# A change to a kernel

A Trainium2 kernel in raw Bass. Each change is traced through the code before it is run; then its result is given, and at the end why.

## The inputs

From the reference program:

~~~python
kernel_name = 'mk_gnn_preln_d1_gnn_r32_480b9d'
_drawn_inputs = setup_inputs
def setup_inputs(seed: int=0):
    np.random.seed(seed)
    _w = jnp.asarray
    def _rec_inputs():
        import jax
        import jax.numpy as jnp
        _gk = jax.random.key(seed)
        x = -0.000202 + 1 * jax.random.normal(jax.random.fold_in(_gk, 1), (50000, 128), jnp.float32)
        src = jax.random.randint(jax.random.fold_in(_gk, 2), (50000,), 0, 50000, jnp.int32)
        dst = jax.random.randint(jax.random.fold_in(_gk, 3), (50000,), 0, 50000, jnp.int32)
        _o = jnp.argsort(dst, stable=True)
        src = src[_o]
        dst = dst[_o]
        edge_type_32 = jax.random.randint(jax.random.fold_in(_gk, 12), (50000,), 0, 32, jnp.int32)
        edge_weight1 = jax.random.uniform(jax.random.fold_in(_gk, 13), (50000, 1), jnp.float32, 0.0, 0.999998)
        return (x, src, dst, edge_type_32, edge_weight1)
    x, src, dst, edge_type_32, edge_weight1 = _rec_inputs()
    def _L0_gnn_setup():
        import jax, jax.numpy as jnp
        import numpy as np
        N, E, D, F, R, B = (50000, 50000, 128, 128, 32, 8)
        key = jax.random.key(seed)
        ks = jax.random.split(key, 9)
        h = jax.random.normal(ks[0], (N, D), dtype=jnp.float32)
        src = jax.random.randint(ks[1], (E,), 0, N, dtype=jnp.int32)
        dst = jax.random.randint(ks[2], (E,), 0, N, dtype=jnp.int32)
        etype = jax.random.randint(ks[3], (E,), 0, R, dtype=jnp.int32)
        norm = jax.random.uniform(ks[4], (E, 1), dtype=jnp.float32)
        weight = jax.random.normal(ks[5], (B, D, F), dtype=jnp.float32) * (2.0 / (D + F)) ** 0.5
        w_comp = jax.random.normal(ks[6], (R, B), dtype=jnp.float32) * (2.0 / (R + B)) ** 0.5
        loop_weight = jax.random.normal(ks[7], (D, F), dtype=jnp.float32) * (2.0 / (D + F)) ** 0.5
        h_bias = jnp.zeros((F,), dtype=jnp.float32)
        return {'h': h, 'src': src, 'dst': dst, 'etype': etype, 'norm': norm, 'weight': weight, 'w_comp': w_comp, 'loop_weight': loop_weight, 'h_bias': h_bias}
    _L0_gnn_all = _L0_gnn_setup()
    _L0_gnn_in = {k: v for k, v in _L0_gnn_all.items() if k in ('weight', 'w_comp', 'loop_weight', 'h_bias')}
    del _L0_gnn_all
    return {'x': x, 'src': src, 'dst': dst, 'edge_type_32': edge_type_32, 'edge_weight1': edge_weight1, 'L0_gnn_weight': _L0_gnn_in['weight'], 'L0_gnn_w_comp': _L0_gnn_in['w_comp'], 'L0_gnn_loop_weight': _L0_gnn_in['loop_weight'], 'L0_gnn_h_bias': _L0_gnn_in['h_bias']}
def setup_inputs(seed=0):
    import zlib
    import numpy as np
    out = dict(_drawn_inputs(seed))
    spreads = {'L0_gnn_h_bias': (0.0, 0.1)}
    factors = {}
    for name, (base, spread) in spreads.items():
        noise = np.random.default_rng([zlib.crc32(name.encode()), seed]).standard_normal(out[name].shape)
        drawn = base * np.exp(spread * noise) if base else spread * noise
        out[name] = jnp.asarray(drawn.astype(out[name].dtype))
    for name, factor in factors.items():
        out[name] = (out[name] * factor).astype(out[name].dtype)
    return out
~~~

## The kernel

This version passes the check below. Parts that the changes do not touch are left out, as marked.

~~~python
from contextlib import ExitStack
import numpy as np
import concourse.bass as bass
from concourse import mybir
ALU = mybir.AluOpType
ACT = mybir.ActivationFunctionType
F32 = mybir.dt.float32
BF16 = mybir.dt.bfloat16
F16 = mybir.dt.float16
I32 = mybir.dt.int32
AX_X = mybir.AxisListType.X
P = 128
G = 4
RING = 3
TYPES = 7
EPS = 1e-5
HALVES = 2
FIRST = 8
DV = 2
NRING = 4
XRING = 8
SRING = 6
HRING = 2
HALF = P // 2
SEG_P = 104
AHEAD = 2
X_AT = 2
SEG_AT = 2
REL_AT = 6
STATS_AT = 2
STD_AT = 3
RELU_AT = 4
TURN_AT = 5
SUMS_AT = 6
OUT_AT = 5
MODE_STORE = 52
SPAN = 8
CROWD_STEP = 48
ORDER_FROM = 20
ORDER_EVERY = 3
ORDER_STEPS = 9
def sweep(eng, count, step, ring=RING, peel=5, first=0):
    for g in range(first, count):
        step(g, g // ring, g % ring)
def hold(eng, passed):
    eng.sem_inc(passed, 1)
def round_before(n, q, k=1, ring=RING):
    return n + (q - k) // ring
def round_after(n, q, ring=RING):
    return n + (q + 1) // ring
def beyond(g, n):
    return isinstance(g, int) and g >= n
def is_before(g, n):
    return isinstance(g, int) and g < n
def tiles_of(edges):
    return -(-edges // (P * G)) * G
def pad_node(nodes):
    return -(-nodes // P) * P
def build_layer(nc, x, src, dst_cols, dst, dst_next, type_rows, norm, dst_far, weight, mix_weight, loop_weight, bias, out):
    N, D = x.shape
    NT = src.shape[1]
    NG = NT // G
    EP = NT * P
    B = weight.shape[0]
    R = mix_weight.shape[0] // G
    F = loop_weight.shape[1]
    NW = -(-N // P)
    LAST = N - (NW - 1) * P
    NGW = -(-NW // G)
    SEG = SEG_P * HALVES
    FRONT = P
    BINS = NGW * G + SPAN
    STEPS = NGW + SUMS_AT
    DST_PAD = pad_node(N)
    NODES = FRONT + EP + P
    DUMMY = NODES + (NW + 1) * P
    ROWS = DUMMY + P
    C = F + 1
    assert D == P and F == P and R * G == P and 2 * G * P <= 1024 and B == 8
    assert SEG_P < FRONT and DST_PAD == NW * P and BINS <= 511 and NG > MODE_STORE > CROWD_STEP > ORDER_FROM + ORDER_EVERY * ORDER_STEPS and FIRST == 2 * G and NGW == NG
    msgs = nc.dram_tensor("msgs", [ROWS, C], F32, kind="Internal").ap()
    mode = nc.dram_tensor("mode", [1, 1], I32, kind="Internal").ap()
    ctx = ExitStack()
    with ctx:
        def sb(name, shape, dt=F32):
            return ctx.enter_context(nc.sbuf_tensor(name, shape, dt))
        def psum(name, shape, dt=F32):
            return ctx.enter_context(nc.psum_tensor(name, shape, dt))
        def sem(name):
            return ctx.enter_context(nc.semaphore(name))
# ... lines 91 to 101 left out
        w_all = sb("w_all", [P, B, F])
        w_loop = sb("w_loop", [P, F])
        w_mix = sb("w_mix", [P, G * B])
        src_all = sb("src_all", [P, NT], I32)
# ... lines 106 to 141 left out
        xg = sb("xg", [P, RING, G, D])
# ... lines 143 to 146 left out
        std = sb("std", [P, RING, G])
        h = sb("h", [P, RING, G, D])
        hT = sb("hT", [P, RING, G, P])
        idx = sb("idx", [P, RING, G], I32)
        hotT = sb("hotT", [P, RING, P])
        rstd = sb("rstd", [P, RING, G])
        gain = sb("gain", [P, RING, G])
        mix = sb("mix", [P, RING, G, B])
        z = sb("z", [P, RING, 3, F])
        u = sb("u", [P, RING, F])
        sum_a = sb("sum_a", [P, RING, F])
        sum_b = sb("sum_b", [P, RING, F])
        msg = sb("msg", [P, RING, G, C])
        xw = sb("xw", [P, XRING, G, D])
        nstats = sb("nstats", [P, NRING, G, 6])
# ... lines 162 to 180 left out
        y_ps = [psum(f"y_ps{b}", [P, B // 2, F]) for b in range(5)]
        win_ps = psum("win_ps", [P, G, F])
        hT_ps = psum("hT_ps", [P, G, P])
        mix_ps = psum("mix_ps", [P, 512])
        def product(t, base):
            high = base >= B // 2
            return y_ps[(2 * t + (0 if high else 1)) % 5][:, base % (B // 2), :]
        s_iotas = sem("s_iotas")
        passed = {e: sem(f"passed_{e}") for e in ("sp", "pool", "act", "pe", "dve")}
        s_step = sem("s_step")
# ... lines 191 to 217 left out
        s_start = sem("s_start")
        s_mode = sem("s_mode")
        s_table = sem("s_table")
        s_idx = sem("s_idx")
        s_gather = [sem(f"s_gather{i}") for i in range(RING * G)]
        s_bn = sem("s_bn")
        s_mean = sem("s_mean")
# ... lines 225 to 232 left out
        s_mix_ps = sem("s_mix_ps")
        s_hT = sem("s_hT")
        s_hT_sb = sem("s_hT_sb")
        s_y_high = sem("s_y_high")
        s_y = sem("s_y")
        s_z_high = sem("s_z_high")
        s_z = sem("s_z")
        s_u = sem("s_u")
        s_a = sem("s_a")
        s_b = sem("s_b")
        s_msg = sem("s_msg")
        s_dst_col = sem("s_dst_col")
        s_stored = [sem(f"s_stored{q}") for q in range(RING)]
# ... lines 246 to 269 left out
        n_x = [sem(f"n_x{q}") for q in range(XRING)]
# ... lines 271 to 282 left out
        n_res = sem("n_res")
        n_out = [sem(f"n_out{q}") for q in range(NRING)]
        X_WIN = x[0:(NW - 1) * P, :].rearrange("(w p) d -> p w d", p=P)
        OUT_WIN = out[0:(NW - 1) * P, :].rearrange("(w p) d -> p w d", p=P)
        LAST_FULL = NW - 1 - (NGW - 1) * G
        def node_group(g, at):
            return g - at if 0 <= g - at < NGW else None
        def windows_of(k):
            return G if k < NGW - 1 else LAST_FULL + 1
        def x_loads(k):
            return 1 if k < NGW - 1 else 1 + (LAST_FULL > 0)
        block = ctx.enter_context(nc.Block())
        @block.sync
        def _(sp):
            def load_types(c):
                if c >= 2:
                    sp.wait_ge(s_hot, (c - 1) * TYPES)
                groups = min(TYPES, NG - c * TYPES)
                load_type_rows(c % 2, 2 if c == 0 else 0, groups, c * TYPES, s_types[c % 2])
            def load_type_rows(half, lo, hi, g, done):
                for j in range(G):
                    sp.dma_start(type_bc[R * j:R * j + R, half, lo:hi, :],
                                 type_rows[j:j + 1, g + lo:g + hi, :].to_broadcast([R, hi - lo, P])).then_inc(done, 16)
# ... lines 306 to 332 left out
                             ones[SEG_P:SEG_P + 1, :].unsqueeze(1).to_broadcast([1, HRING * G, P])).then_inc(s_loop, 16)
                sp.wait_ge(s_front, 1)
                sp.dma_start(msgs[0:FRONT, :], cz[:, :]).then_inc(s_front_st, 16)
            def load_windows(k):
                windows, q = windows_of(k), k % SRING
                if k == 0:
                    sp.wait_ge(s_start, 1)
                    sp.wait_ge(s_front_st, 16)
                last = min(k + AHEAD, NG) - 1
                for g in range(max(0, last - RING + 1) if k == 0 or last == NG - 1 else last, last + 1):
                    sp.wait_ge(s_stored[g % RING], 16 * (g // RING + 1))
                if k >= SRING:
                    sp.wait_ge(n_y, k - SRING + 1)
                _, rows = nc.values_load_multi_w_load_instructions(
                    row_tab[0:1, bass.ds(k * G, windows)], (mybir.EngineType.SP,), min_val=0, max_val=ROWS - SEG,
                    skip_runtime_bounds_check_because="a window's row is clamped to the rows of the edges")
                for j, row in enumerate(rows):
                    sp.dma_start(seg[0:SEG_P, q, j, :, :],
                                 msgs[bass.ds(row, SEG), :].rearrange("(c p) f -> p c f", c=HALVES)
                                 ).then_inc(n_seg[q], 16)
            def store_results(k):
                r = k % NRING
                sp.wait_ge(n_res, k + 1)
                if k < NGW - 1:
                    sp.dma_start(OUT_WIN[:, k * G:(k + 1) * G, :], res[:, r, :, :]).then_inc(n_out[r], 16)
                else:
                    if LAST_FULL:
                        sp.dma_start(OUT_WIN[:, k * G:k * G + LAST_FULL, :], res[:, r, 0:LAST_FULL, :]).then_inc(n_out[r], 16)
                    sp.dma_start(out[(NW - 1) * P:N, :], res[0:LAST, r, LAST_FULL, :]).then_inc(n_out[r], 16)
            for g in range(NGW + OUT_AT):
                if node_group(g, SEG_AT) is not None:
                    load_windows(g - SEG_AT)
                if g < NG:
                    store_messages(g, g // RING, g % RING)
# ... lines 367 to 375 left out
            with sp.If(compact > 0):
# ... lines 377 to 407 left out
                sp.dma_start(out[(NW - 1) * P:N, :], res[0:LAST, 0, LAST_FULL, :]).then_inc(f_out, 16)
                sp.wait_ge(f_out, 16 * (NGW - 1 + x_loads(g)))
        @block.gpsimd
        def _(pool):
            nc.gpsimd.iota(iota_i[:, :], [[1, P]], base=0, channel_multiplier=0).then_inc(s_iotas, 1)
            nc.gpsimd.iota(part_i[:, :], [[0, 1]], base=0, channel_multiplier=1).then_inc(s_iotas, 1)
            nc.gpsimd.iota(win_i[:, :], [[P, BINS]], base=0, channel_multiplier=0).then_inc(s_iotas, 1)
            pool.wait_ge(s_src_first, 16)
            def add_pair(t, r):
                pool.wait_ge(s_z, t + 1)
                nc.gpsimd.tensor_tensor(u[:, r, :], z[:, r, 0, :], z[:, r, 1, :], ALU.add).then_inc(s_u, 1)
            def dst_column(g, n, q):
                if not is_before(g, RING):
                    pool.wait_ge(s_stored[q], n * 16)
                nc.gpsimd.tensor_copy(msg[:, q, :, F:C], dst_c[:, bass.ds(g * G, G)].unsqueeze(2)).then_inc(s_dst_col, 1)
            def gains(g, q):
                if g == 0:
                    pool.wait_ge(s_norm_first, 16)
                if g == 2:
                    pool.wait_ge(s_norm, 16)
                pool.wait_ge(s_rstd, g + 1)
                if not is_before(g, RING):
                    pool.wait_ge(s_mix, g - (RING - 1))
                nc.gpsimd.tensor_tensor(gain[:, q, :], norm_all[:, bass.ds(g * G, G)], rstd[:, q, :],
                                        ALU.mult).then_inc(s_gain, 1)
            def relative(k):
                r, q, windows = k % NRING, k % SRING, windows_of(k)
                pool.wait_ge(n_seg[q], k // SRING * (16 * G) + 16 * windows)
                if k >= NRING:
                    pool.wait_ge(n_pick, k - (NRING - 1))
                nc.gpsimd.tensor_tensor(rel[:, r, 0:windows, :], seg[0:SEG_P, q, 0:windows, :, F],
                                        half_off[0:SEG_P, k * G:k * G + windows, :],
                                        ALU.subtract).then_inc(n_rel, 1)
            def load_x(k):
                q = k % XRING
                if k >= XRING:
                    pool.wait_ge(n_res, k - XRING + 1)
                if k < NGW - 1:
                    pool.dma_start(xw[:, q, :, :], X_WIN[:, k * G:(k + 1) * G, :]).then_inc(n_x[q], 16)
                else:
                    if LAST_FULL:
                        pool.dma_start(xw[:, q, 0:LAST_FULL, :], X_WIN[:, k * G:k * G + LAST_FULL, :]).then_inc(n_x[q], 16)
                    pool.dma_start(xw[0:LAST, q, LAST_FULL, :], x[(NW - 1) * P:N, :]).then_inc(n_x[q], 16)
            def gathers(g, n, q):
                if not beyond(g, NG):
                    if g == FIRST // G:
                        pool.wait_ge(s_src, 16)
                    if not is_before(g, RING):
                        pool.wait_ge(s_gather[q * G + G - 1], n * 16)
                    nc.gpsimd.tensor_copy(idx[:, q, :], src_all[:, bass.ds(g * G, G)]).then_inc(s_idx, 1)
                    pool.wait_ge(s_idx, g + 1)
                    if not is_before(g, RING):
                        pool.wait_ge(s_relu, g * G - (RING - 1) * G)
                if g == 2:
                    gains(0, 0)
                for j in range(G):
                    if g == 2 and j == G - 1:
                        add_pair(0, 0)
                    if not beyond(g, NG):
                        nc.gpsimd.indirect_dma_start(
                            xg[:, q, j, :], None, x, bass.IndirectOffsetOnAxis(ap=idx[:, q, j:j + 1], axis=0)
                        ).then_inc(s_gather[q * G + j], 16)
                    if j == (0 if g == 3 else 2) and 3 <= g < NG + 2:
                        gains(g - 2, (q - 2) % RING)
                    if g == 3 and j < G - 1:
                        add_pair(j + 1, (j + 1) % RING)
                    if 4 <= g < NG + 3:
                        add_pair(g * G + (j - 3 * G), (q * G + j) % RING)
                if 2 <= g < NG + 2:
                    if is_before(g, 3):
                        pool.wait_ge(s_dst_c, 16)
                    dst_column(g - 2, round_before(n, q, 2), (q - 2) % RING)
                if node_group(g, X_AT) is not None:
                    load_x(g - X_AT)
                if node_group(g, REL_AT) is not None:
                    relative(g - REL_AT)
            sweep(pool, NGW + REL_AT, gathers)
            pool.wait_ge(s_table, 16)
            compact = pool.value_load(mode, min_val=0, max_val=1)
            with pool.If(compact > 0):
                pool.wait_ge(c_zero_st, (NW + 3) * 16)
                with pool.Fori(0, NT) as t:
                    pool.wait_ge(c_idx, t + 1)
# ... lines 491 to 499 left out
        def _(act):
            def scale_bases(g, q, j):
                t, r = g * G + j, (q * G + j) % RING
                if j == 0:
                    act.wait_ge(s_mix, g + 1)
                if not is_before(g, 1) or j >= RING:
                    act.wait_ge(s_a, g * (2 * G) + 2 * (j - RING + 1))
                act.wait_ge(s_y_high, t + 1)
                nc.scalar.activation(z[:, r, 2, :], product(t, B // 2), ACT.Copy,
                                     scale=mix[:, q, j, B // 2:B // 2 + 1]).then_inc(s_z_high, 1)
                act.wait_ge(s_y, t + 1)
                for b in range(2):
                    ins = nc.scalar.activation(z[:, r, b, :], product(t, b), ACT.Copy, scale=mix[:, q, j, b:b + 1])
                ins.then_inc(s_z, 1)
            def group_means(g, n, q):
                if not is_before(g, RING):
                    act.wait_ge(s_hT, g - (RING - 1))
                    act.wait_ge(s_std, g - (RING - 1))
                    act.wait_ge(s_relu, g * G - (RING - 1) * G)
                for j in range(DV, G):
                    act.wait_ge(s_gather[q * G + j], n * 16 + 16)
                    nc.scalar.activation(h[:, q, j, :], xg[:, q, j, :], ACT.Copy, scale=-1.0 / D,
                                         accum_out=neg_mean[:, q, j:j + 1]).then_inc(s_mean_act, 1)
            def group_squares(g, q):
                for j in range(DV, G):
                    act.wait_ge(s_mean_act, (g - 1) * (G - DV) + (j - DV + 1))
                    nc.scalar.activation(h[:, q, j, :], xg[:, q, j, :], ACT.Square, bias=neg_mean[:, q, j:j + 1],
                                         accum_out=squares[:, q, j - DV:j - DV + 1]).then_inc(s_squares, 1)
# ... lines 528 to 543 left out
            def window_hT(k):
                act.wait_ge(n_hT, k + 1)
                if k >= HRING:
                    act.wait_ge(n_y, k - (HRING - 1))
                nc.scalar.activation(hwT[:, k % HRING, :, :], hT_ps[:, :, :], ACT.Copy).then_inc(n_hT_sb, 1)
            def step(g, n, q):
                here = g < NG
                def mixing(j):
                    if 1 <= g <= NG:
                        scale_bases(g - 1, (q - 1) % RING, j)
                def normalised(tiles):
                    for j in tiles:
                        nc.scalar.activation(h[:, q, j, :], xg[:, q, j, :], ACT.Relu,
                                             bias=neg_mean[:, q, j:j + 1]).then_inc(s_relu, 1)
                def window(j):
                    k = node_group(g, RELU_AT)
                    if k is not None and j < windows_of(k):
                        window_relu(k, j)
                mixing(0)
                if here:
                    act.wait_ge(s_mean, g + 1)
                    act.wait_ge(s_squares, g * (G - DV))
                    if not is_before(g, RING):
                        act.wait_ge(s_hT, g - (RING - 1))
                    normalised(range(0, G // 2))
                    if not is_before(g, RING):
                        act.wait_ge(s_rstd, g - (RING - 1))
                    nc.scalar.activation(std[:, q, 0:DV], mv[:, q, :, 1], ACT.Sqrt, bias=eps_col[:, 0:1])
                    nc.scalar.activation(std[:, q, DV:G], squares[:, q, :], ACT.Sqrt, bias=eps_col[:, 0:1],
                                         scale=1.0 / D).then_inc(s_std, 1)
                if node_group(g, STD_AT) is not None:
                    window_std(g - STD_AT)
                window(0)
                mixing(1)
                if here:
                    normalised(range(G // 2, G))
                if node_group(g, TURN_AT) is not None:
                    window_hT(g - TURN_AT)
                window(1)
                mixing(2)
                if here:
                    act.wait_ge(s_hT, g + 1)
                    if not is_before(g, RING):
                        act.wait_ge(s_y, g * G - (RING - 1) * G)
                    nc.scalar.activation(hT[:, q, :, :], hT_ps[:, :, :], ACT.Copy).then_inc(s_hT_sb, 1)
                window(2)
                if not beyond(g, NG - 1):
                    group_means(g + 1, round_after(n, q), (q + 1) % RING)
                mixing(3)
                if not beyond(g, NG - 1):
                    group_squares(g + 1, (q + 1) % RING)
                window(3)
# ... lines 596 to 601 left out
            def sign(k):
                nc.scalar.activation(signs[:, k, :], dst_f[:, :], ACT.Sign, bias=limits[:, k:k + 1], scale=-1.0,
                                     accum_out=below_sum[:, k:k + 1]).then_inc(s_below, 1)
            def first_relu(j):
                nc.scalar.activation(h[:, 0, j, :], xg[:, 0, j, :], ACT.Relu, bias=neg_mean[:, 0, j:j + 1]).then_inc(s_relu, 1)
# ... lines 607 to 639 left out
        def _(pe):
# ... lines 641 to 647 left out
                if half == 1:
                    mm.then_inc(s_hist, 1)
            pe.wait_ge(s_weights, 16)
            def product_high(g, q, j):
                t = g * G + j
                if t >= 3:
                    pe.wait_ge(s_a, 2 * (t - 2))
                nc.tensor.matmul(y_ps[2 * t % 5][:, :, :], hT[:, q, j, :], w_all[:, B // 2:B, :],
                                 start=True, stop=True).then_inc(s_y_high, 1)
            def product_low(g, q, j):
                t = g * G + j
                if t >= 2:
                    pe.wait_ge(s_b, 3 * (t - 1))
                nc.tensor.matmul(y_ps[(2 * t + 1) % 5][:, :, :], hT[:, q, j, :], w_all[:, 0:B // 2, :],
                                 start=True, stop=True).then_inc(s_y, 1)
            def window_transposes(k):
                pe.wait_ge(n_h, k + 1)
                for j in range(windows_of(k)):
                    mm = nc.tensor.transpose(hT_ps[:, j, :], hw[:, k % HRING, j, :], ident[:, :])
                mm.then_inc(n_hT, 1)
            def self_loop(v, j):
                nc.tensor.matmul(win_ps[:, j, :], hwT[:, v, j, :], w_loop[:, :], start=j == 0, stop=False)
            def edge_sums(v, q, windows):
                for j in range(windows):
                    for c in range(HALVES):
                        mm = nc.tensor.matmul(win_ps[:, j, :][c * HALF:(c + 1) * HALF],
                                              pick[:, v, j, c, :][0:SEG_P + 1], seg[0:SEG_P + 1, q, j, c, 0:F],
                                              start=False, stop=j == windows - 1)
                return mm
            def window_self(k, j):
                if j == 0:
                    if k == 0:
                        pe.wait_ge(s_loop, 16 * 3)
                        pe.wait_ge(s_meta, 1)
                    pe.wait_ge(n_hT_sb, k + 1)
                    if k > 0:
                        pe.wait_ge(n_res, k)
                if j < windows_of(k):
                    self_loop(k % HRING, j)
            def window_sums(k):
                pe.wait_ge(n_pick, k + 1)
                edge_sums(k % HRING, k % SRING, windows_of(k)).then_inc(n_y, 1)
            def step(g, n, q):
                def messages(j, k=None):
                    if 1 <= g <= NG:
                        if j == 0:
                            pe.wait_ge(s_hT_sb, g)
                        if g == 1 and j == 0:
                            pe.wait_ge(s_all, 16)
                        product_high(g - 1, (q - 1) % RING, j)
                    if k is not None:
                        window_self(k, 2 * j)
                    if 1 <= g <= NG:
                        product_low(g - 1, (q - 1) % RING, j)
                    if k is not None:
                        window_self(k, 2 * j + 1)
                messages(0, node_group(g, SUMS_AT))
                messages(1, node_group(g, SUMS_AT))
                if node_group(g, TURN_AT) is not None:
                    window_transposes(g - TURN_AT)
                if node_group(g, SUMS_AT) is not None:
                    window_sums(g - SUMS_AT)
                messages(2)
                if g < NG:
                    pe.wait_ge(s_hot, g + 1)
                    if not is_before(g, 1):
                        pe.wait_ge(s_mix, g)
                    if g == CROWD_STEP:
                        pe.wait_ge(s_crowded, 1)
                        nc.tensor.matmul(mix_ps[0:1, 0:1], ones16[:, :], crowded16[:, :], start=True, stop=True)
                    nc.tensor.matmul(mix_ps[:, P:P + G * B], hotT[:, q, :], w_mix[:, :],
                                     start=True, stop=True).then_inc(s_mix_ps, 1)
                    if is_before(g, 1):
                        count_bins(0)
                    pe.wait_ge(s_relu, g * G + G)
                    if node_group(g, TURN_AT) is not None:
                        pe.wait_ge(n_hT_sb, g - TURN_AT + 1)
                    for j in range(G):
                        mm = nc.tensor.transpose(hT_ps[:, j, :], h[:, q, j, :], ident[:, :])
                    mm.then_inc(s_hT, 1)
                messages(3)
# ... lines 729 to 756 left out
        def _(dve):
# ... lines 758 to 848 left out
            def choose_mode():
# ... lines 850 to 855 left out
                nc.vector.tensor_copy(mode_i[:, :], mode_f[:, 1:2]).then_inc(s_mode, 1)
            def add(acc, t, c, base, first):
                return nc.vector.scalar_tensor_tensor(out=acc, in0=product(t, base), scalar=c[:, base:base + 1],
                                                      in1=first, op0=ALU.mult, op1=ALU.add)
            def sum_high(g, q, j, base):
                r, before = (q * G + j) % RING, g * (3 * G) + 3 * j + (base - 5)
                if base == 5:
                    dve.wait_ge(s_z_high, g * G + j + 1)
                    first = z[:, r, 2, :]
                    if not is_before(g, 1) or j >= RING:
                        dve.wait_ge(s_msg, g * G + j - (RING - 1))
                else:
                    dve.wait_ge(s_b, before)
                    first = sum_b[:, r, :]
                add(sum_b[:, r, :], g * G + j, mix[:, q, j, :], base, first).then_inc(s_b, 1)
            def sum_low(g, q, j, base):
                r, before = (q * G + j) % RING, g * (2 * G) + 2 * j + (base - 2)
                if base == 2:
                    dve.wait_ge(s_u, g * G + j + 1)
                    first = u[:, r, :]
                else:
                    dve.wait_ge(s_b, g * (3 * G) + 3 * j + 3)
                    dve.wait_ge(s_a, before)
                    first = sum_a[:, r, :]
                add(sum_a[:, r, :], g * G + j, mix[:, q, j, :], base, first).then_inc(s_a, 1)
            def message(g, n, q, j):
                r = (q * G + j) % RING
                if j == 0 and not is_before(g, RING):
                    dve.wait_ge(s_stored[q], n * 16)
                dve.wait_ge(s_a, g * (2 * G) + 2 * j + 2)
                nc.vector.tensor_tensor(msg[:, q, j, 0:F], sum_a[:, r, :], sum_b[:, r, :], ALU.add).then_inc(s_msg, 1)
            def tile_slot(g, n, q, j, more):
                now = not is_before(g, 1) and not beyond(g, NG + 1)
                p = g - 1, round_before(n, q), (q - 1) % RING
                b = p if j else (g - 2, round_before(n, q, 2), (q - 2) % RING)
                bj = (j - 1) % G
                past = (1 if j else 2) <= g <= (NG if j else NG + 1)
                an, aq = round_after(n, q), (q + 1) % RING
                if now:
                    sum_high(p[0], p[2], j, 5)
                if past:
                    sum_low(b[0], b[2], bj, 2)
                if now:
                    sum_high(p[0], p[2], j, 6)
                if past:
                    sum_low(b[0], b[2], bj, 3)
                if more:
                    dve.wait_ge(s_gather[aq * G + j], an * 16 + 16)
                    if j == 0 and not is_before(g, RING - 1):
                        dve.wait_ge(s_bn, g * (2 * DV) - (RING - 2) * (2 * DV))
                        dve.wait_ge(s_std, g - (RING - 2))
                        dve.wait_ge(s_relu, g * G - (RING - 2) * G)
                    nc.vector.bn_stats(stats[:, aq, j, :], xg[:, aq, j, :]).then_inc(s_bn, 1)
                if now:
                    sum_high(p[0], p[2], j, 7)
                if more:
                    dve.wait_ge(s_bn, g * (2 * DV) + (2 * DV + 2 * j + 1))
                if past:
                    message(*b, bj)
                if more:
                    nc.vector.bn_aggr(mv[:, aq, j, :], stats[:, aq, j, :]).then_inc(s_bn, 1)
            def one_hot(g, q):
                if not is_before(g, RING):
                    dve.wait_ge(s_mix_ps, g - (RING - 1))
                if g == 0:
                    dve.wait_ge(s_types_first, 16 * G)
                if g % TYPES == (2 if g < TYPES else 0):
                    dve.wait_ge(s_types[g // TYPES % 2], 16 * G * (g // TYPES // 2 + 1))
                nc.vector.tensor_scalar(hotT[:, q, :], type_bc[:, g // TYPES % 2, g % TYPES, :], kind_f[:, 0:1], None,
                                        ALU.is_equal).then_inc(s_hot, 1)
            def means(g, q):
                dve.wait_ge(s_bn, g * (2 * DV) + 2 * DV)
                nc.vector.tensor_scalar(neg_mean[:, q, 0:DV], mv[:, q, :, 0], -1.0, None, ALU.mult).then_inc(s_mean, 1)
            def window_stats(k, j):
                if j == 0:
                    dve.wait_ge(n_x[k % XRING], 16 * (k // XRING + x_loads(k)))
                nc.vector.bn_stats(nstats[:, k % NRING, j, :], xw[:, k % XRING, j, :]).then_inc(n_bn, 1)
# ... lines 933 to 938 left out
            def window_rstd(k):
                r = k % NRING
                dve.wait_ge(n_std, k + 1)
                nc.vector.reciprocal(nrstd[:, r, :], nstd[:, r, :]).then_inc(n_rstd, 1)
            def window_shift(k):
                r = k % NRING
                dve.wait_ge(n_rstd, k + 1)
                nc.vector.scalar_tensor_tensor(out=shift[:, r, :], in0=nmv[:, r, :, 0], scalar=-1.0,
                                               in1=nrstd[:, r, :], op0=ALU.mult, op1=ALU.mult).then_inc(n_shift, 1)
# ... lines 948 to 954 left out
            def window_rows(k):
                if k >= HRING:
                    dve.wait_ge(n_y, k - (HRING - 1))
                dve.wait_ge(n_rel, k + 1)
                one_hot_rows(k % HRING, k % NRING, windows_of(k)).then_inc(n_pick, 1)
            def results(r, q, windows):
                return nc.vector.scalar_tensor_tensor(out=res[:, r, 0:windows, :], in0=win_ps[:, 0:windows, :], scalar=0.0,
                                                      in1=xw[:, q, 0:windows, :], op0=ALU.max, op1=ALU.add)
            def window_results(k):
                r = k % NRING
                dve.wait_ge(n_y, k + 1)
                if k >= NRING:
                    dve.wait_ge(n_out[r], 16 * (k // NRING))
                results(r, k % XRING, windows_of(k)).then_inc(n_res, 1)
            def step(g, n, q):
                more, here = not beyond(g, NG - 1), not beyond(g, NG)
                def stats_of(j):
                    k = node_group(g, STATS_AT)
                    if k is not None and j < windows_of(k):
                        window_stats(k, j)
                tile_slot(g, n, q, 0, more)
                stats_of(0)
                tile_slot(g, n, q, 1, more)
                stats_of(1)
                if here:
                    dve.wait_ge(s_std, g + 1)
                    if not is_before(g, RING):
                        dve.wait_ge(s_gain, g - (RING - 1))
                    nc.vector.reciprocal(rstd[:, q, :], std[:, q, :]).then_inc(s_rstd, 1)
                if more:
                    means(g + 1, (q + 1) % RING)
                if node_group(g, TURN_AT) is not None:
                    window_rows(g - TURN_AT)
                if node_group(g, SUMS_AT) is not None:
                    window_results(g - SUMS_AT)
                tile_slot(g, n, q, 2, False)
                stats_of(2)
                if here:
                    dve.wait_ge(s_gain, g + 1)
                    dve.wait_ge(s_mix_ps, g + 1)
                    if g == CROWD_STEP:
                        nc.vector.tensor_copy(mode_f[:, 0:1], mix_ps[0:1, 0:1]).then_inc(s_crowded_sum, 1)
                    nc.vector.tensor_tensor(mix[:, q, :, :],
                                            mix_ps[:, P:P + G * B].rearrange("p (t b) -> p t b", t=G),
                                            gain[:, q, :].unsqueeze(2).to_broadcast([P, G, B]),
                                            ALU.mult).then_inc(s_mix, 1)
                if node_group(g, STD_AT) is not None:
                    window_rstd(g - STD_AT)
                tile_slot(g, n, q, 3, False)
                stats_of(3)
                if more:
                    one_hot(g + 1, (q + 1) % RING)
                if node_group(g, STD_AT) is not None:
                    window_shift(g - STD_AT)
                if node_group(g, STATS_AT) is not None:
                    window_means(g - STATS_AT)
                if g >= ORDER_FROM and (g - ORDER_FROM) % ORDER_EVERY == 0 and (g - ORDER_FROM) // ORDER_EVERY < ORDER_STEPS:
                    order_step((g - ORDER_FROM) // ORDER_EVERY)
                if g == CROWD_STEP + 1:
                    choose_mode()
# ... lines 1015 to 1100 left out
def kernel(**inputs):
# ... lines 1102 to 1105 left out
    def give(name, a):
        arrays[name] = np.ascontiguousarray(a)
        args.append(nc.dram_tensor(name, arrays[name].shape, mybir.dt.from_np(arrays[name].dtype),
                                   kind="ExternalInput").ap())
    N = inputs["x"].shape[0]
    tiles = tiles_of(inputs["src"].shape[0])
    def edge_row(name, pad):
        a = inputs[name].reshape(-1)
        rows = np.full((P * tiles,), pad, a.dtype)
        rows[0:a.shape[0]] = a
        return rows
    def group_cols(name, pad):
        return edge_row(name, pad).reshape(tiles // G, P, G).transpose(1, 0, 2).reshape(P, tiles)
# ... lines 1119 to 1124 left out
    R, B = w_comp.shape
# ... lines 1126 to 1140 left out
    args.append(nc.dram_tensor("out", inputs["x"].shape, F32, kind="ExternalOutput").ap())
# ... lines 1142 to 1145 left out
~~~

## The check

Each version is built for the chip and then run in the instruction-level simulator with its race detector on. The run must end, and the outputs must be finite and agree with the reference within bounds. A version can fail by a data race, a semaphore race, a deadlock, NaN or inf, wrong values, a read of memory that it has not written, or a refusal by the build. The simulator fills memory that was never written with NaN and refuses most reads of bytes that still belong to an earlier tile. The race detector takes semaphore waits and drains, with what follows from them, as order. Queue order serves between TensorE's matmuls and transposes, except in the row-tile case below; on another engine it does not order a compute instruction's write after an earlier compute instruction's read, whatever the distance. It also counts as data races, when nothing orders them, two engines on one PSUM bank and 32-partition quadrant, reads included; two matmuls from different row tiles of one tiling mode into one bank and quadrant; and two Pool instructions in which different Q7 cores both read or both write the same 16 partitions, the cores being counted from each operand's start partition. A wait on an engine's compute instruction covers its earlier compute instructions. Most reads of SBUF or PSUM bytes last written under another tensor's name are refused, padding included.

## Change 1, to the kernel above

~~~diff
--- before.py
+++ after.py
@@ -147,15 +147,13 @@
         std = sb("std", [P, RING, G])
         h = sb("h", [P, RING, G, D])
         hT = sb("hT", [P, RING, G, P])
-        idx = sb("idx", [P, RING, G], I32)
         hotT = sb("hotT", [P, RING, P])
         rstd = sb("rstd", [P, RING, G])
         gain = sb("gain", [P, RING, G])
         mix = sb("mix", [P, RING, G, B])
         z = sb("z", [P, RING, 3, F])
         u = sb("u", [P, RING, F])
-        sum_a = sb("sum_a", [P, RING, F])
-        sum_b = sb("sum_b", [P, RING, F])
+        part = sb("part", [P, RING, F])
         msg = sb("msg", [P, RING, G, C])
         xw = sb("xw", [P, XRING, G, D])
         nstats = sb("nstats", [P, NRING, G, 6])
@@ -184,7 +182,7 @@
         mix_ps = psum("mix_ps", [P, 512])
         def product(t, base):
             high = base >= B // 2
-            return y_ps[(2 * t + (0 if high else 1)) % 5][:, base % (B // 2), :]
+            return y_ps[(2 * t + (1 if high else 0)) % 5][:, base % (B // 2), :]
         s_iotas = sem("s_iotas")
         passed = {e: sem(f"passed_{e}") for e in ("sp", "pool", "act", "pe", "dve")}
         s_step = sem("s_step")
@@ -218,7 +216,6 @@
         s_start = sem("s_start")
         s_mode = sem("s_mode")
         s_table = sem("s_table")
-        s_idx = sem("s_idx")
         s_gather = [sem(f"s_gather{i}") for i in range(RING * G)]
         s_bn = sem("s_bn")
         s_mean = sem("s_mean")
@@ -233,13 +230,13 @@
         s_mix_ps = sem("s_mix_ps")
         s_hT = sem("s_hT")
         s_hT_sb = sem("s_hT_sb")
-        s_y_high = sem("s_y_high")
+        s_y_low = sem("s_y_low")
         s_y = sem("s_y")
-        s_z_high = sem("s_z_high")
-        s_z = sem("s_z")
+        s_z_pair = sem("s_z_pair")
+        s_z_third = sem("s_z_third")
         s_u = sem("s_u")
-        s_a = sem("s_a")
-        s_b = sem("s_b")
+        s_v = sem("s_v")
+        s_sum = sem("s_sum")
         s_msg = sem("s_msg")
         s_dst_col = sem("s_dst_col")
         s_stored = [sem(f"s_stored{q}") for q in range(RING)]
@@ -333,6 +330,16 @@
                              ones[SEG_P:SEG_P + 1, :].unsqueeze(1).to_broadcast([1, HRING * G, P])).then_inc(s_loop, 16)
                 sp.wait_ge(s_front, 1)
                 sp.dma_start(msgs[0:FRONT, :], cz[:, :]).then_inc(s_front_st, 16)
+            def load_x(k):
+                q = k % XRING
+                if k >= XRING:
+                    sp.wait_ge(n_res, k - XRING + 1)
+                if k < NGW - 1:
+                    sp.dma_start(xw[:, q, :, :], X_WIN[:, k * G:(k + 1) * G, :]).then_inc(n_x[q], 16)
+                else:
+                    if LAST_FULL:
+                        sp.dma_start(xw[:, q, 0:LAST_FULL, :], X_WIN[:, k * G:k * G + LAST_FULL, :]).then_inc(n_x[q], 16)
+                    sp.dma_start(xw[0:LAST, q, LAST_FULL, :], x[(NW - 1) * P:N, :]).then_inc(n_x[q], 16)
             def load_windows(k):
                 windows, q = windows_of(k), k % SRING
                 if k == 0:
@@ -359,7 +366,12 @@
                     if LAST_FULL:
                         sp.dma_start(OUT_WIN[:, k * G:k * G + LAST_FULL, :], res[:, r, 0:LAST_FULL, :]).then_inc(n_out[r], 16)
                     sp.dma_start(out[(NW - 1) * P:N, :], res[0:LAST, r, LAST_FULL, :]).then_inc(n_out[r], 16)
+            sp.wait_ge(s_gather[2 * G - 1], 16)
+            for k in range(X_AT):
+                load_x(k)
             for g in range(NGW + OUT_AT):
+                if g + X_AT < NGW:
+                    load_x(g + X_AT)
                 if node_group(g, SEG_AT) is not None:
                     load_windows(g - SEG_AT)
                 if g < NG:
@@ -413,9 +425,14 @@
             nc.gpsimd.iota(part_i[:, :], [[0, 1]], base=0, channel_multiplier=1).then_inc(s_iotas, 1)
             nc.gpsimd.iota(win_i[:, :], [[P, BINS]], base=0, channel_multiplier=0).then_inc(s_iotas, 1)
             pool.wait_ge(s_src_first, 16)
-            def add_pair(t, r):
-                pool.wait_ge(s_z, t + 1)
+            def add_three(t, r):
+                pool.wait_ge(s_z_pair, t + 1)
+                if t >= RING:
+                    pool.wait_ge(s_sum, (B // 2) * (t - RING) + 1)
                 nc.gpsimd.tensor_tensor(u[:, r, :], z[:, r, 0, :], z[:, r, 1, :], ALU.add).then_inc(s_u, 1)
+                pool.wait_ge(s_u, t + 1)
+                pool.wait_ge(s_z_third, t + 1)
+                nc.gpsimd.tensor_tensor(u[:, r, :], u[:, r, :], z[:, r, 2, :], ALU.add).then_inc(s_v, 1)
             def dst_column(g, n, q):
                 if not is_before(g, RING):
                     pool.wait_ge(s_stored[q], n * 16)
@@ -438,47 +455,31 @@
                 nc.gpsimd.tensor_tensor(rel[:, r, 0:windows, :], seg[0:SEG_P, q, 0:windows, :, F],
                                         half_off[0:SEG_P, k * G:k * G + windows, :],
                                         ALU.subtract).then_inc(n_rel, 1)
-            def load_x(k):
-                q = k % XRING
-                if k >= XRING:
-                    pool.wait_ge(n_res, k - XRING + 1)
-                if k < NGW - 1:
-                    pool.dma_start(xw[:, q, :, :], X_WIN[:, k * G:(k + 1) * G, :]).then_inc(n_x[q], 16)
-                else:
-                    if LAST_FULL:
-                        pool.dma_start(xw[:, q, 0:LAST_FULL, :], X_WIN[:, k * G:k * G + LAST_FULL, :]).then_inc(n_x[q], 16)
-                    pool.dma_start(xw[0:LAST, q, LAST_FULL, :], x[(NW - 1) * P:N, :]).then_inc(n_x[q], 16)
             def gathers(g, n, q):
                 if not beyond(g, NG):
                     if g == FIRST // G:
                         pool.wait_ge(s_src, 16)
-                    if not is_before(g, RING):
-                        pool.wait_ge(s_gather[q * G + G - 1], n * 16)
-                    nc.gpsimd.tensor_copy(idx[:, q, :], src_all[:, bass.ds(g * G, G)]).then_inc(s_idx, 1)
-                    pool.wait_ge(s_idx, g + 1)
                     if not is_before(g, RING):
                         pool.wait_ge(s_relu, g * G - (RING - 1) * G)
                 if g == 2:
                     gains(0, 0)
                 for j in range(G):
                     if g == 2 and j == G - 1:
-                        add_pair(0, 0)
+                        add_three(0, 0)
                     if not beyond(g, NG):
                         nc.gpsimd.indirect_dma_start(
-                            xg[:, q, j, :], None, x, bass.IndirectOffsetOnAxis(ap=idx[:, q, j:j + 1], axis=0)
+                            xg[:, q, j, :], None, x, bass.IndirectOffsetOnAxis(ap=src_all[:, g * G + j:g * G + j + 1], axis=0)
                         ).then_inc(s_gather[q * G + j], 16)
+                    if g == 3 and j < G - 1:
+                        add_three(j + 1, (j + 1) % RING)
                     if j == (0 if g == 3 else 2) and 3 <= g < NG + 2:
                         gains(g - 2, (q - 2) % RING)
-                    if g == 3 and j < G - 1:
-                        add_pair(j + 1, (j + 1) % RING)
                     if 4 <= g < NG + 3:
-                        add_pair(g * G + (j - 3 * G), (q * G + j) % RING)
+                        add_three(g * G + (j - 3 * G), (q * G + j) % RING)
                 if 2 <= g < NG + 2:
                     if is_before(g, 3):
                         pool.wait_ge(s_dst_c, 16)
                     dst_column(g - 2, round_before(n, q, 2), (q - 2) % RING)
-                if node_group(g, X_AT) is not None:
-                    load_x(g - X_AT)
                 if node_group(g, REL_AT) is not None:
                     relative(g - REL_AT)
             sweep(pool, NGW + REL_AT, gathers)
@@ -502,15 +503,12 @@
                 t, r = g * G + j, (q * G + j) % RING
                 if j == 0:
                     act.wait_ge(s_mix, g + 1)
-                if not is_before(g, 1) or j >= RING:
-                    act.wait_ge(s_a, g * (2 * G) + 2 * (j - RING + 1))
-                act.wait_ge(s_y_high, t + 1)
-                nc.scalar.activation(z[:, r, 2, :], product(t, B // 2), ACT.Copy,
-                                     scale=mix[:, q, j, B // 2:B // 2 + 1]).then_inc(s_z_high, 1)
-                act.wait_ge(s_y, t + 1)
-                for b in range(2):
-                    ins = nc.scalar.activation(z[:, r, b, :], product(t, b), ACT.Copy, scale=mix[:, q, j, b:b + 1])
-                ins.then_inc(s_z, 1)
+                if t >= RING:
+                    act.wait_ge(s_v, t - RING + 1)
+                act.wait_ge(s_y_low, t + 1)
+                nc.scalar.activation(z[:, r, 0, :], product(t, 0), ACT.Copy, scale=mix[:, q, j, 0:1])
+                nc.scalar.activation(z[:, r, 1, :], product(t, 1), ACT.Copy, scale=mix[:, q, j, 1:2]).then_inc(s_z_pair, 1)
+                nc.scalar.activation(z[:, r, 2, :], product(t, 2), ACT.Copy, scale=mix[:, q, j, 2:3]).then_inc(s_z_third, 1)
             def group_means(g, n, q):
                 if not is_before(g, RING):
                     act.wait_ge(s_hT, g - (RING - 1))
@@ -648,17 +646,17 @@
                 if half == 1:
                     mm.then_inc(s_hist, 1)
             pe.wait_ge(s_weights, 16)
+            def product_low(g, q, j):
+                t = g * G + j
+                if t >= 3:
+                    pe.wait_ge(s_msg, t - 2)
+                nc.tensor.matmul(y_ps[2 * t % 5][:, :, :], hT[:, q, j, :], w_all[:, 0:B // 2, :],
+                                 start=True, stop=True).then_inc(s_y_low, 1)
             def product_high(g, q, j):
                 t = g * G + j
-                if t >= 3:
-                    pe.wait_ge(s_a, 2 * (t - 2))
-                nc.tensor.matmul(y_ps[2 * t % 5][:, :, :], hT[:, q, j, :], w_all[:, B // 2:B, :],
-                                 start=True, stop=True).then_inc(s_y_high, 1)
-            def product_low(g, q, j):
-                t = g * G + j
                 if t >= 2:
-                    pe.wait_ge(s_b, 3 * (t - 1))
-                nc.tensor.matmul(y_ps[(2 * t + 1) % 5][:, :, :], hT[:, q, j, :], w_all[:, 0:B // 2, :],
+                    pe.wait_ge(s_sum, (B // 2) * (t - 2) + 1)
+                nc.tensor.matmul(y_ps[(2 * t + 1) % 5][:, :, :], hT[:, q, j, :], w_all[:, B // 2:B, :],
                                  start=True, stop=True).then_inc(s_y, 1)
             def window_transposes(k):
                 pe.wait_ge(n_h, k + 1)
@@ -688,23 +686,21 @@
                 pe.wait_ge(n_pick, k + 1)
                 edge_sums(k % HRING, k % SRING, windows_of(k)).then_inc(n_y, 1)
             def step(g, n, q):
-                def messages(j, k=None):
+                def messages(j):
                     if 1 <= g <= NG:
                         if j == 0:
                             pe.wait_ge(s_hT_sb, g)
                         if g == 1 and j == 0:
                             pe.wait_ge(s_all, 16)
+                        product_low(g - 1, (q - 1) % RING, j)
                         product_high(g - 1, (q - 1) % RING, j)
-                    if k is not None:
-                        window_self(k, 2 * j)
-                    if 1 <= g <= NG:
-                        product_low(g - 1, (q - 1) % RING, j)
-                    if k is not None:
-                        window_self(k, 2 * j + 1)
-                messages(0, node_group(g, SUMS_AT))
-                messages(1, node_group(g, SUMS_AT))
+                messages(0)
+                messages(1)
                 if node_group(g, TURN_AT) is not None:
                     window_transposes(g - TURN_AT)
+                if node_group(g, SUMS_AT) is not None:
+                    for j in range(G):
+                        window_self(g - SUMS_AT, j)
                 if node_group(g, SUMS_AT) is not None:
                     window_sums(g - SUMS_AT)
                 messages(2)
@@ -857,48 +853,40 @@
             def add(acc, t, c, base, first):
                 return nc.vector.scalar_tensor_tensor(out=acc, in0=product(t, base), scalar=c[:, base:base + 1],
                                                       in1=first, op0=ALU.mult, op1=ALU.add)
-            def sum_high(g, q, j, base):
-                r, before = (q * G + j) % RING, g * (3 * G) + 3 * j + (base - 5)
-                if base == 5:
-                    dve.wait_ge(s_z_high, g * G + j + 1)
-                    first = z[:, r, 2, :]
-                    if not is_before(g, 1) or j >= RING:
-                        dve.wait_ge(s_msg, g * G + j - (RING - 1))
-                else:
-                    dve.wait_ge(s_b, before)
-                    first = sum_b[:, r, :]
-                add(sum_b[:, r, :], g * G + j, mix[:, q, j, :], base, first).then_inc(s_b, 1)
-            def sum_low(g, q, j, base):
-                r, before = (q * G + j) % RING, g * (2 * G) + 2 * j + (base - 2)
-                if base == 2:
-                    dve.wait_ge(s_u, g * G + j + 1)
+            def partial(g, q, j, base):
+                t, r = g * G + j, (q * G + j) % RING
+                before = (B // 2) * t + base - 3
+                if base == 3:
+                    dve.wait_ge(s_v, t + 1)
+                    if t >= RING:
+                        dve.wait_ge(s_msg, t - RING + 1)
                     first = u[:, r, :]
                 else:
-                    dve.wait_ge(s_b, g * (3 * G) + 3 * j + 3)
-                    dve.wait_ge(s_a, before)
-                    first = sum_a[:, r, :]
-                add(sum_a[:, r, :], g * G + j, mix[:, q, j, :], base, first).then_inc(s_a, 1)
+                    if base == 4:
+                        dve.wait_ge(s_y, t + 1)
+                    dve.wait_ge(s_sum, before)
+                    first = part[:, r, :]
+                add(part[:, r, :], t, mix[:, q, j, :], base, first).then_inc(s_sum, 1)
             def message(g, n, q, j):
-                r = (q * G + j) % RING
+                t, r = g * G + j, (q * G + j) % RING
                 if j == 0 and not is_before(g, RING):
                     dve.wait_ge(s_stored[q], n * 16)
-                dve.wait_ge(s_a, g * (2 * G) + 2 * j + 2)
-                nc.vector.tensor_tensor(msg[:, q, j, 0:F], sum_a[:, r, :], sum_b[:, r, :], ALU.add).then_inc(s_msg, 1)
-            def tile_slot(g, n, q, j, more):
+                dve.wait_ge(s_sum, (B // 2) * (t + 1))
+                add(msg[:, q, j, 0:F], t, mix[:, q, j, :], B - 1, part[:, r, :]).then_inc(s_msg, 1)
+            def tile_slot(g, n, q, j, more, nodes):
                 now = not is_before(g, 1) and not beyond(g, NG + 1)
                 p = g - 1, round_before(n, q), (q - 1) % RING
                 b = p if j else (g - 2, round_before(n, q, 2), (q - 2) % RING)
                 bj = (j - 1) % G
                 past = (1 if j else 2) <= g <= (NG if j else NG + 1)
                 an, aq = round_after(n, q), (q + 1) % RING
+                if past:
+                    partial(b[0], b[2], bj, 6)
+                nodes(j)
+                if past:
+                    message(*b, bj)
                 if now:
-                    sum_high(p[0], p[2], j, 5)
-                if past:
-                    sum_low(b[0], b[2], bj, 2)
-                if now:
-                    sum_high(p[0], p[2], j, 6)
-                if past:
-                    sum_low(b[0], b[2], bj, 3)
+                    partial(p[0], p[2], j, 3)
                 if more:
                     dve.wait_ge(s_gather[aq * G + j], an * 16 + 16)
                     if j == 0 and not is_before(g, RING - 1):
@@ -907,13 +895,12 @@
                         dve.wait_ge(s_relu, g * G - (RING - 2) * G)
                     nc.vector.bn_stats(stats[:, aq, j, :], xg[:, aq, j, :]).then_inc(s_bn, 1)
                 if now:
-                    sum_high(p[0], p[2], j, 7)
+                    partial(p[0], p[2], j, 4)
                 if more:
                     dve.wait_ge(s_bn, g * (2 * DV) + (2 * DV + 2 * j + 1))
-                if past:
-                    message(*b, bj)
-                if more:
                     nc.vector.bn_aggr(mv[:, aq, j, :], stats[:, aq, j, :]).then_inc(s_bn, 1)
+                if now:
+                    partial(p[0], p[2], j, 5)
             def one_hot(g, q):
                 if not is_before(g, RING):
                     dve.wait_ge(s_mix_ps, g - (RING - 1))
@@ -972,10 +959,8 @@
                     k = node_group(g, STATS_AT)
                     if k is not None and j < windows_of(k):
                         window_stats(k, j)
-                tile_slot(g, n, q, 0, more)
-                stats_of(0)
-                tile_slot(g, n, q, 1, more)
-                stats_of(1)
+                tile_slot(g, n, q, 0, more, stats_of)
+                tile_slot(g, n, q, 1, more, stats_of)
                 if here:
                     dve.wait_ge(s_std, g + 1)
                     if not is_before(g, RING):
@@ -987,8 +972,7 @@
                     window_rows(g - TURN_AT)
                 if node_group(g, SUMS_AT) is not None:
                     window_results(g - SUMS_AT)
-                tile_slot(g, n, q, 2, False)
-                stats_of(2)
+                tile_slot(g, n, q, 2, False, stats_of)
                 if here:
                     dve.wait_ge(s_gain, g + 1)
                     dve.wait_ge(s_mix_ps, g + 1)
@@ -1000,8 +984,7 @@
                                             ALU.mult).then_inc(s_mix, 1)
                 if node_group(g, STD_AT) is not None:
                     window_rstd(g - STD_AT)
-                tile_slot(g, n, q, 3, False)
-                stats_of(3)
+                tile_slot(g, n, q, 3, False, stats_of)
                 if more:
                     one_hot(g + 1, (q + 1) % RING)
                 if node_group(g, STD_AT) is not None:
~~~

### Trace

1. Hunks in order.
 - SBUF: `idx`, `sum_a`, `sum_b` go; `part` [P, RING, F] comes. Space shrinks.
 - `product`: low bases move to bank 2t%5, high bases to (2t+1)%5.
 - Semaphores: `s_idx`, `s_y_high`, `s_z_high`, `s_z`, `s_a`, `s_b` go; `s_y_low`, `s_z_pair`, `s_z_third`, `s_v`, `s_sum` come.
 - SP: gains `load_x`, a wait on `s_gather[7]`, two loads before the loop, then `load_x(g + X_AT)`.
 - Pool: `add_pair` becomes `add_three`; gathers index from `src_all`; at g=3 `gains` follows the add; `load_x` goes.
 - ACT: `scale_bases` makes z0, z1, z2 from the low bank.
 - PE: low product first, new waits; `window_self` calls move after `window_transposes`.
 - DVE: `partial` for bases 3..6, `message` folds base 7; `tile_slot` is reordered and calls `nodes(j)`.

2. Sizes: NG = 98, NT = 392, NW = 391, NGW = 98, LAST = 80, LAST_FULL = 2, so the last group has 3 windows. `(q * G + j) % RING` equals t % 3, since 4g+j is taken mod 3 and q = g % 3.

3. Bank reuse. `product_low(t)` writes 2t%5. Its previous owner is index 2t-5 = 2(t-3)+1, the high product of t-3, whose last reader is `message(t-3)`. `pe.wait_ge(s_msg, t - 2)` closes it. `product_high(t)` writes the bank of index 2(t-2), the low product of t-2, read by ACT (0,1,2) and DVE (3). `s_sum >= 4(t-2)+1` means base 3 of t-2 is done, and that one waited `s_v >= t-1`, after ACT's third read. At t=2 the banks are 4 and 0, the latter held by low(0), with s_sum>=1. At t=3 low takes bank 1 with s_msg>=1. At t=391 the waits are 389 and 1557 of 1568. Closed.

4. Can ACT and DVE meet in one bank? DVE base 3 of t follows `dve.wait_ge(s_v, t + 1)`, hence z_third of t. Later DVE reads are in bank (2t+1)%5 while ACT goes on to (2t+2)%5. They are different banks. The Trainium skill's PSUM page makes any cross-engine pair on one bank and quadrant an error, so this matters; the waits keep them apart. High data are ready by `dve.wait_ge(s_y, t + 1)` at base 4.

5. `s_sum` count. DVE order is 6 of t-1, message t-1, then 3, 4, 5 of t. Values before base 4, 5, 6 are 4t+1, 4t+2, 4t+3; the message waits 4t+4. At t=0: 3,4,5 in step 1 slot 0, 6 and message in slot 1. At t=391: 3,4,5 in step 98 slot 3, and 6 in step 99 slot 0, allowed by `NG + 1`. Each in-place read of `part` has its wait. Reuse of `part` by t+3 waits `s_msg >= t+1`. Values: bases 0,1,2 in u, 3..6 in part, 7 in msg; all eight appear once.

6. z and u. ACT overwrites z[r] after `s_v >= t-2`, so both Pool reads of t-3 are over. Pool overwrites u[r] after `s_sum >= 4(t-3)+1`, so DVE read it. The second Pool add waits its own `s_u`. `s_z_pair` sits on z1, issued after z0 on ACT; a wait on it covers the earlier one. Every Pool operand starts at partition 0, so cores keep their own 16 partitions.

7. Is the write of `mix[:, q]` ordered after DVE's own reads for group g-3, now including `message`? In step g, base 3 of t=4(g-1) waits `s_msg >= 4g-6`, above the 4(g-2) needed. ACT's reads of that slot are covered through `s_v`. Closed.

8. Startup cycle? Pool g=2: `gains(0,0)`, then at j=3 `add_three(0,0)`. ACT step 1 makes z of tile 0 once mix 1 exists. DVE step 1 slot 1 needs s_v>=2, so `add_three(1)` must precede `gains(1)`, which needs rstd 2 after that slot. At g=3, j=0 the add stands first. Then gains(1), add_three(2) after ACT `mixing(2)`, and add_three(3), which needs z_pair 4. ACT `mixing(3)` waits s_v>=1 and y_low 4, the latter on s_msg>=1. Met. ACT's `group_means(2)` needs gather (2,3), issued straight after add_three(0).

9. Steady cycle? In Pool iteration g+2, adds j=0,1 precede `gains(g)` at j=2. DVE step g needs just those two before its rstd, and slot 2 needs the add after the gain. For g=50, tiles 196 and 197, then gains(50), then 198. No cycle. Last adds: Pool g=100 takes 388..391, made by ACT step 98.

10. Gather without `idx`. Column g*G+j of `src_all` is [P,1] int32, loaded under `s_src_first` for columns 0..7 and `s_src` from g=2. The removed wait on the previous gather is replaced by `s_relu >= 4g-8`: relu of group g-3 waited `s_mean` and `s_squares`, which waited all four gathers. So increments of one `s_gather` never overlap. SP's `s_gather[7] >= 16` is met by group 1 alone, since group 4 starts later. Pool reaches that gather with no new wait on SP's loop.

11. x loads from SP. k=0,1 come up front, k=g+2 in iteration g, the last k=97 at g=95. For k>=8, `n_res >= k-7` frees slot k%8. SP at iteration g wants DVE step g's result (g-6), while the previous iteration's message store already concerns group g-1, finished by DVE in step g+1. DVE first needs x(g+2) in step g+4. No cycle. The last group adds 32, matching `x_loads`. `window_stats` still waits `n_x` at j=0; it moved earlier within the slot only, and `nstats` reuse is ordered by `n_std` waited for in step k-1.

12. Does moving `window_self` uncover `hT_ps`? Formerly its `n_hT_sb >= g-5` wait preceded `window_transposes(g-5)`. Through g=98, `s_hT_sb >= g` in `messages(0)` covers ACT's earlier `window_hT(g-6)`. At g=99 that wait is absent. What remains is `n_h >= g-4`: ACT step g-1 calls `window_hT(g-6)` before `window(1)`, and the relu completing group g-5 is at j=3, or j=2 for the last group. A wait on it covers the earlier copy. The body of `window_relu` is left out, but the transposes need all its windows, and its call place is printed. Closed on the printed lines.

13. `hT` reuse waits `s_y`, now the high product, still issued second per tile, so both reads are covered. `win_ps` still starts at j=0 under `n_res >= k`, before `edge_sums`. `message` has one PSUM tensor input, legal on VectorE.

14. Left out: `count_bins`, `order_step`, `choose_mode`, `window_relu`, `store_messages` and the compact path; nothing is concluded from them. The physical order of banks at the first tiles, 0,1,2,3,4, is unchanged.

15. No fault was found. The riskiest access is the final `window_transposes` into `hT_ps` after g=98, closed by `pe.wait_ge(n_h, k + 1)` and ACT's order of calls; next is `product_high` over low(t-2), closed by its `s_sum` wait. The forecast is a pass.

Verdict before the run: it passes the check (chance of passing: 83 in 100).

### Result

The version passed the check.

## Why change 1 passed

A near version deadlocked:

~~~text
DeadlockException: Deadlock detected!
simulate(): machine quiescent with 13 timeline(s) still parked — deadlock:
  Core 0: DVE waits for PL, PL waits for DVE.
  The program has branches, so an instruction said to be still to come may never run.
  Core 0: DVE is stuck at I-18697 (TensorScalarPtr, kernel.py:854): s_v (Sem168) is 1 and must be >= 2. PL I-4039 (TensorTensor, kernel.py:435) would add 1, but comes 3 instructions after I-4034, where PL is stuck; 390 more instructions would add to it.
[cut]
~~~

From that version to this one:

~~~diff
--- before.py
+++ after.py
@@ -471,8 +471,8 @@
                             xg[:, q, j, :], None, x, bass.IndirectOffsetOnAxis(ap=src_all[:, g * G + j:g * G + j + 1], axis=0)
                         ).then_inc(s_gather[q * G + j], 16)
+                    if g == 3 and j < G - 1:
+                        add_three(j + 1, (j + 1) % RING)
                     if j == (0 if g == 3 else 2) and 3 <= g < NG + 2:
                         gains(g - 2, (q - 2) % RING)
-                    if g == 3 and j < G - 1:
-                        add_three(j + 1, (j + 1) % RING)
                     if 4 <= g < NG + 3:
                         add_three(g * G + (j - 3 * G), (q * G + j) % RING)
~~~

The tight place is startup. In step 1, slot 1, DVE runs `partial` with base 3 for tile 1, behind `dve.wait_ge(s_v, t + 1)`, that is `s_v` >= 2. Only after that slot comes `nc.vector.reciprocal(rstd[:, q, :], std[:, q, :])` for group 1. Pool's `gains(1)` waits for that reciprocal through `pool.wait_ge(s_rstd, g + 1)`. So Pool must finish `add_three(1)` first, and `add_three(j + 1, (j + 1) % RING)` ahead of `gains(g - 2, ...)` at g=3, j=0 gives that order.

The near version has the two calls swapped. Its message shows DVE parked with `s_v` 1 where 2 is needed, and Pool stuck at I-4034, three instructions before I-4039, which would add it. That Pool is stuck in `gains(1)` is likely; the message names no wait there.

The kernel before the change had the old order safely. Its slot 1 used `sum_high` on `s_z_high` from ACT, and `sum_low` of tile 0 on `s_u` >= 1, given at g=2. Tile 1's Pool sum was needed only in slot 2, after the reciprocal. The rule comes from the code's waits on in-order engine streams, and the message confirms it.

The trace in hindsight. Step 8 decided it: it asked about a startup cycle and derived that `add_three(1)` must precede `gains(1)`, exactly what the near version violates. Step 15 ranks `window_transposes` as riskiest, while the run at hand exposes the Pool order of step 8. Step 12 leans in part on the unprinted body of `window_relu`, and step 11 on that of `store_messages`; the pass settles both for the simulator only. The PSUM bank sharing of steps 3 and 4 is likewise settled there, not on a chip.

To carry over. When a change makes a consumer wait on another engine's result earlier in its step, walk the first trips of both engines and check that the producer emits that result before any wait on something the consumer does later.
